# A change to a kernel

A Trainium2 kernel in raw Bass. Each change is traced through the code before it is run; then its result is given, and at the end why.

## The kernel

This version passes the check below. Parts that the changes do not touch are left out, as marked.

~~~python
from contextlib import ExitStack
import concourse.bass as bass
from concourse import mybir
F32 = mybir.dt.float32
F32R = mybir.dt.float32r
U32 = mybir.dt.uint32
I32 = mybir.dt.int32
ACT = mybir.ActivationFunctionType
ALU = mybir.AluOpType
AX = mybir.AxisListType
P = 128
B, T, D = 2, 2048, 256
KD = D // P
# ... lines 14 to 19 left out
GNORM = 16.0
E0, NE = 14, 16
IN0, SH0, IN1 = 176, 352, 96
NB, NB1 = 80, 48
HM, PH, NST = 48, 64, 128
# ... lines 25 to 63 left out
    act.activation(out, x, ACT.Ln, bias=eps).then_inc(ph[name + "_ln"], 1)
    need(act, ph, **{name + "_ln": 1})
    act.activation(out, out, ACT.Exp, scale=-0.5).then_inc(ph[name], 1)
# ... lines 67 to 73 left out
        bank = ctx.enter_context(nc.psum_tensor("bank", [P, 8, TS], F32))
        tab = sb("tab", [P, TABLE_W])
        def col(name):
            a, b = _cols[name]
            return tab[:, a:b]
# ... lines 79 to 178 left out
def layer0(nc, pool, bank, xT, gla_w, gla_wo, ffn0, m_dram, ffn_dram, wi_dram, wo_dram, acc_dram, moe0, rows_dram,
           sorted_dram, disp, swdge, col, colk):
    G = B * NS
    NF = ffn0.shape[0]
    NX = -(-SH0 // P)
    NT = NF + NX
    NG = G * NJ
    MLP, RF = MLP_W, 3
    with ExitStack() as own:
# ... lines 188 to 192 left out
        small = sb("small", [P, 2])
        x = sb("x", [P, KD, TS])
        zeros = sb("zeros", [P, D])
        ph = Phase(nc, pool)
# ... lines 197 to 219 left out
        ln = sb("ln", [P, 2, TS])
        r2 = sb("r2", [P, TS])
        xn = sb("xn", [P, 3, KD, TS])
        base = sb("base", [P, 3, KD, TS])
        h = sb("h", [P, KD, TS])
        h_hi, h_lo = sb("h_hi", [P, KD, TS], F32R), sb("h_lo", [P, KD, TS], F32R)
        rt = router_tiles(sb, "rt0_")
        v = sb("v", [P, 2, NJ, D])
        sgate = sb("sgate", [P, 2, KD, TS])
        g_l, g_m, cum, rest, eb, enb = (sb(n, [P, TS]) for n in ("g_l", "g_m", "cum", "rest", "eb", "enb"))
        qe, ke, kl = sb("qe", [P, TS]), sb("ke", [P, TS]), sb("kl", [P, TS])
# ... lines 231 to 240 left out
        hs, xo = sb("hs", [P, KD, TS]), sb("xo", [P, KD, TS])
# ... lines 242 to 244 left out
        f_hi, f_lo = sb("f_hi0", [P, KD, TS], F32R), sb("f_lo0", [P, KD, TS], F32R)
# ... lines 246 to 249 left out
        ph = Phase(nc, pool)
# ... lines 251 to 253 left out
        def done(eng, name, g, per=1):
            if g >= 0:
                eng.wait_ge(ph[name], (g + 1) * per)
        def has(g):
            return 0 <= g < G
# ... lines 259 to 266 left out
        def split_of(k, i):
            n = k * PER + i
            return n if 0 <= k and n < SPLITS else None
# ... lines 270 to 277 left out
        BEATS = range(-1, G + 2)
        with nc.Block(no_gpsimd_drain=True) as block:
            @block.sync
            def _(sp):
                def fetch(n):
# ... lines 283 to 296 left out
                    else:
                        sp.dma_start(s_raw[:], m_dram[n - NT, :, 0:MP_CS]).then_inc(ph["s_raw"], 16)
                def keep(n):
# ... lines 300 to 304 left out
                    else:
                        sp.dma_start(wi_dram[n - NT], s_out[:, 0:2 * MP_IN].bitcast(F32)).then_inc(ph["s_kept"], 16)
                        sp.dma_start(wo_dram[n - NT], s_out[:, 2 * MP_IN:2 * MP_IN + MP_OUT].bitcast(F32)).then_inc(ph["s_kept"], 16)
# ... lines 308 to 317 left out
                for k in BEATS:
# ... lines 319 to 335 left out
                    if not has(f):
                        keep(split_of(k, 1))
                        fetch(split_of(k, 2))
                        keep(split_of(k, 2))
                        fetch(split_of(k, 3))
                        keep(split_of(k, 3))
                    else:
                        for t in range(NT):
                            hidden_weights(f, t)
                            if t == 2:
                                keep(split_of(k, 1))
                                fetch(split_of(k, 2))
# ... lines 348 to 354 stand in the diff
                sp.dma_start(acc_dram[bb, :, :, ts], base[:, (G - 1) % 3]).then_inc(ph[f"kept{(G - 1) % 3}"], 16)
                for r in range(3):
                    done(sp, f"kept{r}", (G - 1 - r) // 3, 16)
# ... lines 358 to 360 left out
            def _(pe):
                def scores(c, j):
                    if j == 0:
                        done(pe, "evac", c - 2)
                        done(pe, "ke", c)
# ... lines 366 to 383 left out
                def outputs(c, j):
                    done(pe, "am", c * NJ + j)
                    for u in range(2):
                        n = 2 * j + u
                        done(pe, "state", c * NC0 + n - 1)
                        for gr in range(2):
# ... lines 390 to 392 left out
                            for q in range(4):
                                hh = 4 * gr + q
                                i = pe.matmul(o[q * HV:(q + 1) * HV, :], v[ROWS[u], c % 2, j, hh * HV:(hh + 1) * HV],
# ... lines 396 to 407 stand in the diff
                            i = pe.matmul(bank[:, 5, j * 2 * E0:(j + 1) * 2 * E0], xn[:, a % 3, k, j * P:(j + 1) * P],
                                          colk("router0")[:, k, :], start=k == 0, stop=k == KD - 1)
                    i.then_inc(ph["logits"], 1)
                def query_key(a):
                    done(pe, "h_lo", a)
                    done(pe, "ln_out", a)
                    done(pe, "um", (a - 1) * NC0 + NC0 - 1)
                    done(pe, "r2_ln", a - 2)
# ... lines 416 to 424 left out
                def token_rows(a):
# ... lines 426 to 428 left out
                    for j in range(NJ):
                        for k in range(KD):
                            o = (j % 2) * D + k * P
                            i = pe.transpose(bank[:, 4 + j // 2, o:o + P], xn[:, a % 3, k, j * P:(j + 1) * P], col("ident"))
                    i.then_inc(ph["xt"], 1)
                def ranks():
                    done(pe, "pick", G - 1)
                    done(pe, "sgate", G - 1)
                    done(pe, "su2", (G - 3) * NT + NT - 1)
                    n = NG * E0
                    pick = pick_all[:].rearrange("p g e -> p (g e)")
                    pe.matmul(bank[:, 4, 0:n], col("causal128"), pick, start=True, stop=True)
                    pe.matmul(bank[:, 5, 0:n], col("mean"), pick, start=True, stop=True).then_inc(ph["ranks"], 1)
                def values(a):
                    done(pe, "x_tok", a)
                    for j in range(NJ):
                        o = bank[:, 4 + j // 2, (j % 2) * D:(j % 2) * D + D]
                        for k in range(KD):
                            js = slice(j * P, j * P + P)
                            i = mm3(pe, o, (h_hi[:, k, js], h_lo[:, k, js]), (w_hi[:, k, 512:768], w_lo[:, k, 512:768]),
                                    k == 0, k == KD - 1)
                    i.then_inc(ph["v_ps"], 1)
                def output_gate(a):
                    done(pe, "v", a)
                    for n in range(KD):
                        for k in range(KD):
                            cs = slice(256 + n * P, 256 + n * P + P)
                            i = mm3(pe, bank[:, 4 + n, :], (w_hi[:, k, cs], w_lo[:, k, cs]),
                                    (h_hi[:, k, :], h_lo[:, k, :]), k == 0, k == KD - 1)
# ... lines 458 to 482 left out
                def down(f, t):
                    n = f * NT + t
                    done(pe, "u_lo", n)
                    if t == 0:
                        done(pe, "hr_ln", min(f + 1, G - 1))
                        done(pe, "evac", f - 1)
                    for m in range(KD):
                        o = 2 * KD * P + m * P
                        i = mm3(pe, bank[:, 6 + m, :], (fw[:, n % RF, o:o + P], fw[:, n % RF, MLP + o:MLP + o + P]),
                                (u_hi[:, n % 2, :], u_lo[:, n % 2, :]), t == 0, t == NT - 1)
                    i.then_inc(ph["down"], 1)
# ... lines 494 to 508 left out
                def variance(a):
# ... lines 510 to 512 left out
                    i.then_inc(ph["var"], 1)
                def second_square(c):
                    done(pe, "sqy", c)
                    done(pe, "kl", min(c + 1, G - 1))
                    for k in range(KD):
                        i = pe.matmul(bank[:, 3, :], col("mean"), xo[:, k, :], start=k == 0, stop=k == KD - 1)
                    i.then_inc(ph["yms"], 1)
                def turn(a):
                    done(pe, "kl", a)
                    done(pe, "y", a - 1)
# ... lines 523 to 542 stand in the diff
                        token_rows(a)
                    if has(c):
                        outputs(c, 2)
                        scores(c, 3)
                    if has(a):
                        values(a)
                    if has(c):
                        outputs(c, 3)
# ... lines 551 to 558 left out
                    for t in range(1, NT):
                        if has(f):
                            gate_up(f, t)
# ... lines 562 to 577 stand in the diff
                    done(act, name + "_ln", g)
                    act.activation(out, out, ACT.Exp, scale=-0.5).then_inc(ph[name], 1)
                def turned(c):
# ... lines 581 to 603 stand in the diff
                    split_in(act, n)
                    split_kept(act, n - 1)
                    w = MLP if n < NT else MP_IN
                    act.activation(s_out[:, 0:w], s_raw[:, 0:w], ACT.Copy).then_inc(ph["high"], 1)
                def tanh_gate(f, t):
                    n = f * NT + t
                    done(act, "fg", n)
                    done(act, "u_lo", n - 2)
                    act.activation(su[:, n % 2], bank[:, 4, :], ACT.Tanh, scale=0.5).then_inc(ph["th"], 1)
                def hidden_high(f, t):
                    n = f * NT + t
                    done(act, "su2", n)
                    done(act, "down", n - 2)
                    act.activation(u_hi[:, n % 2], su[:, n % 2], ACT.Copy).then_inc(ph["u_hi"], 1)
                def high_part(out, src):
                    return act.activation(out, src, ACT.Copy)
                for k in BEATS:
                    a, c, f = k, k - 1, k - 2
                    if has(a):
                        done(act, "rank_ps", a)
                        done(act, "gk_ps", a - 1)
                        done(act, "klt_ps", a - 1)
                        act.activation(lowrank, bank[0:LR, 4, :], ACT.Copy).then_inc(ph["rank"], 1)
                        done(act, "logits", a)
# ... lines 628 to 646 stand in the diff
                                       bank[:, 4:6, :].rearrange("p j d -> p (j d)"), ACT.Copy).then_inc(ph["v"], 1)
                    high(split_of(k, 1))
                    if has(c):
                        done(act, "o_ps", c * NC0 + NC0 - 1)
                        done(act, "onorm", c - 1, 2)
                        for gr in range(2):
                            act.activation(by_chunk(hs[:, gr, :]), heads_out(gr), ACT.Square).then_inc(ph["sqo"], 1)
                    if has(a):
# ... lines 655 to 723 stand in the diff
                    if n == 0:
                        done(pl, "qe", c)
                    done(pl, "a_ps", (c * NC0 + n - 4) // 2)
                    pl.tensor_tensor(qb[:, n % 4], qe[:, n * CH:(n + 1) * CH].unsqueeze(1).broadcast_to([P, H0, CH]),
                                     col("headmask").unsqueeze(2).broadcast_to([P, H0, CH]), ALU.mult).then_inc(ph["qb"], 1)
                def fetch_rows(n):
                    if n == 0:
                        done(pl, "rows", G - 1, 16)
                        done(pl, "rank_ps", G - 1)
                        done(pl, "h_hi", G - 1)
# ... lines 734 to 753 left out
                for k in BEATS:
                    a, c = k, k - 1
                    if has(a):
                        done(pl, "xn", a)
                        done(pl, f"kept{a % 3}", a // 3 - 1, 16)
                        pl.tensor_tensor(base[:, a % 3], x[:], xn[:, a % 3], ALU.add).then_inc(ph["base"], 1)
# ... lines 760 to 783 left out
            def _(dve):
# ... lines 785 to 794 left out
                def core(c, j):
# ... lines 796 to 801 left out
                    for u, o in ((0, bank[:, 7, 0:D]), (1, bank[:, 2, 0:D])):
                        n = 2 * j + u
                        done(dve, "u_ps", c * NC0 + n)
                        done(dve, "state", c * NC0 + n - 2)
                        dve.tensor_tensor(um[:, u], o, col("bdmask"), ALU.mult).then_inc(ph["um"], 1)
# ... lines 807 to 824 stand in the diff
                    dve.tensor_tensor(h_lo[:], h[:], h_hi[:].bitcast(F32), ALU.subtract).then_inc(ph["h_lo"], 1)
                def second_norm(f):
                    done(dve, "r2", f)
# ... lines 828 to 833 stand in the diff
                def wide(t):
                    return t.broadcast_to([P, NJ, E0])
                def route(a):
                    lg = bank[:, 5, 0:NJ * 2 * E0].rearrange("p (j e) -> p j e", j=NJ)
                    done(dve, "rgate", a)
                    dve.scalar_tensor_tensor(rt["one"][:, :, 0:E0], rt["gate"][:], 1.0, lg[:, :, E0:2 * E0],
                                             ALU.add, ALU.mult).then_inc(ph["gated"], 1)
                    done(dve, "gated", a)
                    dve.scalar_tensor_tensor(rt["lg"][:, :, 0:E0], rt["one"][:, :, 0:E0], 0.5, lg[:, :, 0:E0],
# ... lines 843 to 847 left out
                    dve.tensor_reduce(rt["m"][:, :, 0:1], rt["bi"][:, :, 0:E0], AX.X, ALU.max).then_inc(ph["rmax"], 1)
                    done(dve, "rmax", a)
                    dve.tensor_tensor(rt["sh"][:, :, 0:E0], rt["bi"][:, :, 0:E0], wide(rt["m"][:, :, 0:1]), ALU.subtract)\
                        .then_inc(ph["shifted"], 1)
                def choose(a):
                    done(dve, "rexp", a)
                    dve.tensor_reduce(rt["m"][:, :, 1:2], rt["ex"][:, :, 0:E0], AX.X, ALU.add).then_inc(ph["rsum"], 1)
                    done(dve, "rsum", a)
                    dve.reciprocal(rt["m"][:, :, 2:3], rt["m"][:, :, 1:2]).then_inc(ph["rrec"], 1)
# ... lines 857 to 862 left out
                    dve.tensor_tensor(rt["sh"][:, :, 0:E0], rt["pr"][:, :, 0:E0],
                                      col("scale0").unsqueeze(1).broadcast_to([P, NJ, E0]), ALU.mult).then_inc(ph["scaled"], 1)
                    done(dve, "biased", a)
                    for j in range(NJ):
                        dve.max(rt["top"][:, j, :], rt["bi"][:, j, 0:E0]).then_inc(ph["top"], 1)
                    done(dve, "top", a, NJ)
                    for j in range(NJ):
                        dve.max_index(rt["idx"][:, j, :], rt["top"][:, j, :], rt["bi"][:, j, 0:E0]).then_inc(ph["idx"], 1)
                    done(dve, "idx", a, NJ)
                    dve.tensor_copy(rt["idf"][:], rt["idx"][:]).then_inc(ph["idf"], 1)
# ... lines 873 to 876 left out
                    dve.tensor_tensor(one, io, wide(rt["idf"][:, :, 0:1]), ALU.is_equal).then_inc(ph["hot"], 1)
                    dve.tensor_tensor(pick, io, wide(rt["idf"][:, :, 1:2]), ALU.is_equal).then_inc(ph["hot"], 1)
# ... lines 879 to 882 left out
                    dve.scalar_tensor_tensor(comb, rt["sh"][:, :, 0:E0], 1.0, pick, ALU.add, ALU.mult).then_inc(ph["comb"], 1)
# ... lines 884 to 906 left out
                def decay_sum(a):
# ... lines 908 to 913 left out
                    dve.tensor_tensor_scan(cum[:], col("scan64"), g_m[:], 0.0, ALU.mult, ALU.add).then_inc(ph["cum"], 1)
# ... lines 915 to 917 left out
                    dve.tensor_tensor(rest[:].rearrange("p (c t) -> p c t", c=NC0),
                                      c3[:, :, CH - 1:CH].broadcast_to([P, NC0, CH]), c3, ALU.subtract).then_inc(ph["rest"], 1)
                def out_norm(c):
                    done(dve, "hr", c)
                    done(dve, "yms", c - 1)
                    done(dve, "rows", min(c + 1, G - 1), 16)
                    for gr in range(2):
                        dve.tensor_tensor(by_chunk(xo[:, gr, :]), heads_out(gr), by_chunk(hs[:, gr, :]), ALU.mult)\
                            .then_inc(ph["onorm"], 1)
                    done(dve, "onorm", c, 2)
                    dve.scalar_tensor_tensor(xo[:], xo[:], small[:, 0:1], sgate[:, c % 2], ALU.mult, ALU.mult).then_inc(ph["og"], 1)
                def out_low(c):
                    done(dve, "og_hi", c)
                    done(dve, "gla_ps", c - 1)
                    dve.tensor_tensor(og_lo[:], xo[:], og_hi[:].bitcast(F32), ALU.subtract).then_inc(ph["og_lo"], 1)
                def keys(a):
# ... lines 934 to 940 left out
                    dve.tensor_tensor(kl[:], bank[:, 3, :], rest[:], ALU.mult).then_inc(ph["kl"], 1)
                    done(dve, "enb", a)
                    dve.tensor_tensor(ke[:], bank[:, 3, :], enb[:], ALU.mult).then_inc(ph["ke"], 1)
                def hidden(f, t):
                    n = f * NT + t
                    done(dve, "th", n)
                    dve.scalar_tensor_tensor(su[:, n % 2], su[:, n % 2], 1.0, bank[:, 4, :], ALU.add, ALU.mult).then_inc(ph["su"], 1)
                    done(dve, "su", n)
                    done(dve, "fu", n)
                    dve.scalar_tensor_tensor(su[:, n % 2], su[:, n % 2], 0.5, bank[:, 5, :], ALU.mult, ALU.mult).then_inc(ph["su2"], 1)
                def hidden_low(f, t):
                    n = f * NT + t
                    done(dve, "u_hi", n)
                    done(dve, "down", n - 2)
                    dve.tensor_tensor(u_lo[:, n % 2], su[:, n % 2], u_hi[:, n % 2].bitcast(F32), ALU.subtract).then_inc(ph["u_lo"], 1)
                def attention_sum(c):
# ... lines 957 to 959 left out
                    dve.tensor_tensor(y[:], bank[:, 0:2, :], xn[:, c % 3], ALU.add).then_inc(ph["y"], 1)
                    dve.tensor_tensor(base[:, c % 3], bank[:, 0:2, :], base[:, c % 3], ALU.add).then_inc(ph["acc"], 1)
                def centre(a):
                    done(dve, "mean", a)
                    dve.tensor_tensor(xc[:], x[:], both(bank[:, 2, :]), ALU.subtract).then_inc(ph["xc"], 1)
                def scale_out(n):
                    if n is None or n < NT - 1:
                        return
                    if n == NT - 1:
                        done(dve, "low", n - 1)
                        dve.memset(s_raw[:], 0.0).then_inc(ph["s_zero"], 1)
                        return
                    split_in(dve, n)
                    split_kept(dve, n - 1)
                    dve.tensor_scalar(s_out[:, 2 * MP_IN:2 * MP_IN + MP_OUT].bitcast(F32), s_raw[:, MP_IN:MP_VEC],
# ... lines 975 to 1039 stand in the diff
    GU, HH, Q = 2 * IN0, IN0 // 2, 8
    NI2 = NI // 2
    with ExitStack() as own:
# ... lines 1043 to 1047 left out
        with ExitStack() as setup:
# ... lines 1049 to 1056 left out
            with nc.Block(no_gpsimd_drain=True) as block:
                @block.sync
                def _(sp):
                    for i in range(NI):
                        r = i % NI2 * Q
                        sp.dma_start(wd_raw[r:r + Q, :, i // NI2, :],
                                     moe0[i, 0:E0 * Q, 2 * KD * P:MLP_W].rearrange("(e f) d -> f e d", e=E0))\
                            .then_inc(ph[f"down{i // NI2}"], 16)
# ... lines 1065 to 1069 left out
                def _(act):
                    for i in range(NI):
                        act.wait_ge(ph[f"raw{i % RG}"], (i // RG + 1) * 16)
                        for k in range(KD):
                            act.activation(columns(gu_hi, i, k), tile_of(i, k), ACT.Copy).then_inc(ph["high"], 1)
                        if i in (2, 5):
                            h = i // 3
                            act.wait_ge(ph[f"down{h}"], NI2 * 16)
                            act.activation(wd_hi[:, :, h, :], wd_raw[:, :, h, :], ACT.Copy).then_inc(ph["down_high"], 1)
                @block.vector
                def _(dve):
                    for i in range(NI):
                        dve.wait_ge(ph["high"], 2 * (i + 1))
# ... lines 1083 to 1090 left out
        with ExitStack() as blocks:
# ... lines 1092 to 1095 left out
            h_hi, h_lo = sb("h_hi", [HH, 2, 2, P], F32R, blocks), sb("h_lo", [HH, 2, 2, P], F32R, blocks)
# ... lines 1097 to 1099 left out
            def done(eng, name, n):
                if n >= 0:
                    eng.wait_ge(ph[name], n + 1)
            def has(n):
                return 0 <= n < NB
            def rows(n):
                return slice(n * P, (n + 1) * P)
            BEATS = range(-2, NB + 3)
            with nc.Block(no_gpsimd_drain=True) as block:
# ... lines 1109 to 1126 left out
                def _(pe):
# ... lines 1128 to 1152 left out
                    def down(n):
# ... lines 1154 to 1178 left out
                def _(act):
                    def high(n):
                        done(act, "xt", n)
                        done(act, "gu", n - 2)
                        act.activation(x_hi[:, n % 2].rearrange("p k t -> p (k t)"), bank[:, XT + n % 2, 0:D], ACT.Copy)\
                            .then_inc(ph["x_hi"], 1)
# ... lines 1185 to 1188 left out
                    def hidden_high(n):
                        done(act, "ht", n)
                        done(act, "out", n - 2)
                        act.activation(h_hi[:, n % 2].rearrange("p q t -> p (q t)"), bank[0:HH, HT + n % 2, 0:D], ACT.Copy, scale=0.5)\
                            .then_inc(ph["h_hi"], 1)
# ... lines 1194 to 1208 left out
                def _(dve):
# ... lines 1210 to 1220 left out
                    def hidden_low(n):
                        done(dve, "h_hi", n)
                        dve.scalar_tensor_tensor(h_lo[:, n % 2].rearrange("p q t -> p (q t)"), bank[0:HH, HT + n % 2, 0:D], 0.5,
                                                 h_hi[:, n % 2].rearrange("p q t -> p (q t)").bitcast(F32), ALU.mult, ALU.subtract)\
                            .then_inc(ph["h_lo"], 1)
# ... lines 1226 to 1233 left out
def front(nc, pool, bank, wbc, acc_dram, rows_out, sorted_dram, f_dram, a_drams, ea_drams, dec_dram, disp, disp1, swdge,
          st, x_all, col, colk):
    G = B * NS
    NG = NS * NJ
    with ExitStack() as own:
# ... lines 1239 to 1241 left out
        neg_a, small = sb("neg_a", [HM, 2]), sb("small", [P, 1])
        zeros = sb("zeros", [P, D])
        ph = Phase(nc, pool)
# ... lines 1245 to 1263 left out
        RA = 3
        acc = sb("acc", [P, RA, KD, TS])
# ... lines 1266 to 1268 left out
        ln = sb("ln", [P, 2, TS])
        xn = sb("xn", [P, 2, KD, TS])
        hm = sb("hm", [P, KD, TS])
        f_hi, f_lo = sb("f_hi", [P, KD, TS], F32R), sb("f_lo", [P, KD, TS], F32R)
        b_feat = sb("b_feat", [P, TS])
        q = sb("dt_q", [HM, 12, TS])
        absz, ez, u, lnu, d, corr, ru, mx, dt, adt, a_log, rest = (q[:, i, :] for i in range(12))
        ends = sb("dt_ends", [HM, NJ])
        rt = router_tiles(sb, "rt_")
        one_all, pick_all, comb_all = (sb(n, [P, G * NJ, NE]) for n in ("one_all", "pick_all", "comb_all"))
        count, numbers, found = sb("count", [P, 5, NE]), sb("numbers", [P, 2, NB1]), sb("found", [P, 2, NG])
        ph = Phase(nc, pool)
        def done(eng, name, g, per=1):
            if g >= 0:
                eng.wait_ge(ph[name], (g + 1) * per)
        def has(g):
            return 0 <= g < G
# ... lines 1286 to 1295 left out
        BEATS = range(G + 2)
        SCATTER = {NS + 2: (0, 5), NS + 3: (5, 10), NS + 4: (10, NG)}
        with nc.Block(no_gpsimd_drain=True) as block:
# ... lines 1299 to 1331 left out
            def _(pe):
# ... lines 1333 to 1346 left out
                def logits(c):
                    done(pe, "xn", c)
                    done(pe, "tok", c - 2)
                    for j in range(NJ):
                        for k in range(KD):
                            i = pe.matmul(bank[:, 3, j * NE:(j + 1) * NE], xn[:, c % 2, k, j * P:(j + 1) * P],
                                          colk("router1")[:, k, :], start=k == 0, stop=k == KD - 1)
                    i.then_inc(ph["logits"], 1)
# ... lines 1355 to 1390 left out
                def scores(c):
                    done(pe, "c_feat", c)
                    for j in range(NJ):
                        o = c * TS + j * P
                        i = pe.matmul(bank[:, 4, j * P:(j + 1) * P], b_feat[:, j * P:(j + 1) * P],
                                      st["c_feat"][:, o:o + P], start=True, stop=True)
                    i.then_inc(ph["cb_ps"], 1)
# ... lines 1398 to 1548 left out
                        dve.tensor_tensor(rt["sh"][:], rt["lg"][:], wide(rt["m"][:, :, 0:1]), ALU.subtract).then_inc(ph["shifted"], 1)
# ... lines 1550 to 1589 left out
                        dve.tensor_tensor(xn[:, a % 2], xc[:], both(ln[:, 1, :]), ALU.mult).then_inc(ph["xn"], 1)
# ... lines 1591 to 1617 left out
                        dve.tensor_tensor(rt["sh"][:], rt["pr"][:], wide(rt["m"][:, :, 0:1]), ALU.mult).then_inc(ph["scaled"], 1)
# ... lines 1619 to 1624 left out
                        dve.tensor_tensor(comb, rt["sh"][:], pick, ALU.mult).then_inc(ph["comb"], 1)
# ... lines 1626 to 1645 left out
def experts1(nc, pool, bank, moe1, sorted_dram, rows_out, acc_dram, disp1, swdge, x_all, col):
    G = B * NS
    NI = moe1.shape[0]
    GU, HH, Q = 2 * IN1, IN1, 8
    N = B * NB1
    NG = NS * NJ
    with ExitStack() as own:
# ... lines 1653 to 1686 left out
                            act.activation(columns(gu_hi, i, k), tile_of(i, k), ACT.Copy).then_inc(ph["high"], 1)
# ... lines 1688 to 1700 left out
        h_hi, h_lo = sb("h_hi", [HH, 2, P], F32R), sb("h_lo", [HH, 2, P], F32R)
        y = sb("y", [P, RO, D])
        acc = sb("acc", [P, 2, KD, TS])
# ... lines 1704 to 1706 left out
        ph = Phase(nc, pool)
        def done(eng, name, n, per=1):
            if n >= 0:
                eng.wait_ge(ph[name], (n + 1) * per)
        def has(n):
            return 0 <= n < N
# ... lines 1713 to 1717 left out
        BEATS = range(-2, N + 3)
# ... lines 1719 to 1724 left out
        with nc.Block(no_gpsimd_drain=True) as block:
# ... lines 1726 to 1761 left out
            def _(pe):
# ... lines 1763 to 1785 left out
                def down(n):
                    done(pe, "h_lo", n)
                    done(pe, "y", n - 1)
                    e = expert[n]
                    o = bank[:, OUT, 0:D]
                    a, b = h_hi[:, n % 2, :], h_lo[:, n % 2, :]
                    w, v = (t[:, bass.ds(e, 1), :].rearrange("p o d -> p (o d)") for t in (wd_hi, wd_lo))
                    pe.matmul(o, a, w, start=True, stop=False)
                    pe.matmul(o, a, v, start=False, stop=False)
                    pe.matmul(o, b, w, start=False, stop=True).then_inc(ph["out"], 1)
# ... lines 1796 to 1820 left out
            def _(act):
                def high(n):
                    done(act, "xt", n)
                    done(act, "gu", n - 2)
                    act.activation(x_hi[:, n % 2].rearrange("p k t -> p (k t)"), bank[:, IN + n % 2, 0:D], ACT.Copy)\
                        .then_inc(ph["x_hi"], 1)
# ... lines 1827 to 1830 left out
                def hidden_high(n):
                    done(act, "ht", n)
                    done(act, "out", n - 2)
                    act.activation(h_hi[:, n % 2], bank[0:HH, HT, 0:P], ACT.Copy, scale=0.5).then_inc(ph["h_hi"], 1)
# ... lines 1835 to 1885 left out
            def _(dve):
# ... lines 1887 to 1897 left out
                def hidden_low(n):
                    done(dve, "h_hi", n)
                    dve.scalar_tensor_tensor(h_lo[:, n % 2], bank[0:HH, HT, 0:P], 0.5, h_hi[:, n % 2].bitcast(F32),
                                             ALU.mult, ALU.subtract).then_inc(ph["h_lo"], 1)
# ... lines 1902 to 1934 left out
def ssm(nc, pool, bank, m_dram, wi_dram, wo_dram, a_drams, ea_drams, dec_dram, acc_dram, f_dram, outT, st, col):
    with ExitStack() as own:
# ... lines 1937 to 1939 left out
        G = B * NS
        N, R, HALF = G * NCT, 3, NCT // 2
# ... lines 1942 to 1963 left out
        acc = sb("acc", [P, KD, TS])
        X, Z, XT, INTRA, INTER, UPD, OUT = 1, 0, 2, 3, 4, 5, 6
        ph = Phase(nc, pool)
        def done(eng, name, g, per=1):
            if g >= 0:
                eng.wait_ge(ph[name], (g + 1) * per)
        def landed(eng, name, g, per=16):
            eng.wait_ge(ph[f"{name}{g % R}"], (g // R + 1) * per)
        def has(g):
            return 0 <= g < N
# ... lines 1974 to 1979 left out
        BEATS = range(N + 6)
        LAST = NCT - 1
        with nc.Block(no_gpsimd_drain=True) as block:
# ... lines 1983 to 2045 left out
            def _(pe):
# ... lines 2047 to 2055 left out
                def scores(g):
                    done(pe, "mm", g)
                    done(pe, "x_tok", g)
                    done(pe, "t2", g - 1)
                    for j in range(NJ):
                        for h in range(2):
                            i = pe.matmul(bank[h * PH:(h + 1) * PH, INTRA, chunk(j)], x_tok[:, j, h * PH:(h + 1) * PH],
                                          mm[:, h, chunk(j)], start=True, stop=True)
                    i.then_inc(ph["intra"], 1)
# ... lines 2065 to 2124 left out
            def _(act):
# ... lines 2126 to 2138 left out
                def differences(g, h):
# ... lines 2140 to 2143 left out
                    for j in range(NJ):
                        i = act.activation(mt[:, h, chunk(j)], a_wide[:, g % R, h, chunk(j)], ACT.Relu,
                                           bias=a_tok[:, s * NJ + j, 2 * t + h:2 * t + h + 1], scale=-1.0)
# ... lines 2147 to 2190 left out
            def _(pl):
# ... lines 2192 to 2205 left out
                def outputs(g):
                    done(pl, "t2", g)
                    done(pl, "t1", g)
                    done(pl, "ys", g - 1)
                    done(pl, "yz", g - 1)
                    pl.tensor_tensor(y[:], t1[:], t2[:, g % 2], ALU.add).then_inc(ph["y"], 1)
                    done(pl, "y", g)
                    done(pl, "zs", g)
                    done(pl, "out", g - 2)
                    pl.tensor_tensor(yz[:, g % 2], y[:], zs[:, g % NS], ALU.mult).then_inc(ph["yz"], 1)
# ... lines 2216 to 2232 left out
            def _(dve):
# ... lines 2234 to 2269 left out
                def scan(g):
# ... lines 2271 to 2279 left out
                    for j in range(NJ):
# ... lines 2281 to 2286 left out
                        for h in range(2):
                            hs = slice(h * PH, (h + 1) * PH)
# ... lines 2289 to 2395 left out
    for routed, shared, down in (("wg", "sg", False), ("wu", "su", False), ("wd", "sd", True)):
# ... lines 2397 to 2422 left out
~~~

## The check

Each version is built for the chip and then run in the instruction-level simulator with its race detector on. The run must end, and the outputs must be finite and agree with the reference within bounds. A version can fail by a data race, a semaphore race, a deadlock, NaN or inf, wrong values, a read of memory that it has not written, or a refusal by the build. The simulator fills memory that was never written with NaN and refuses most reads of bytes that still belong to an earlier tile.

## Change 1, to the kernel above

~~~diff
--- before.py
+++ after.py
@@ -348,7 +348,7 @@
                             if t == 4:
                                 keep(split_of(k, 2))
                                 fetch(split_of(k, 3))
-                            if t == 7:
+                            if t == 8:
                                 keep(split_of(k, 3))
                 bb, ts = at(G - 1)
                 done(sp, "evac", G - 1)
@@ -396,12 +396,13 @@
                                               am[ROWS[u], hh, :], start=False, stop=True,
                                               tile_position=(u * CH, q * HV))
                         i.then_inc(ph["o_ps"], 1)
-                def first_products(a):
+                def rank(a):
                     done(pe, "su2", (a - 3) * NT + NT - 1)
                     done(pe, "h", a, KD)
                     for k in range(KD):
                         i = pe.matmul(bank[0:LR, 4, :], colk("gk1")[:, k, :], h[:, k, :], start=k == 0, stop=k == KD - 1)
                     i.then_inc(ph["rank_ps"], 1)
+                def logits(a):
                     done(pe, "xn", a)
                     for j in range(NJ):
                         for k in range(KD):
@@ -523,20 +524,23 @@
                     for j in range(NJ):
                         i = pe.transpose(bank[:, 0, j * P:(j + 1) * P], kl[:, j * P:(j + 1) * P], col("ident"))
                     i.then_inc(ph["klt_ps"], 1)
-                for k in BEATS:
+                for k in range(-1, G + 3):
                     a, c, f = k, k - 1, k - 2
+                    if has(a):
+                        rank(a)
+                    if has(f - 1):
+                        down(f - 1, NT - 1)
+                    if has(a):
+                        logits(a)
                     if has(c):
                         scores(c, 0)
-                    if has(a):
-                        first_products(a)
-                    if has(c):
-                        outputs(c, 0)
-                        scores(c, 1)
                     if has(a):
                         decay_gate(a)
                     if a == G:
                         ranks()
                     if has(c):
+                        outputs(c, 0)
+                        scores(c, 1)
                         outputs(c, 1)
                         scores(c, 2)
                     if has(a):
@@ -562,16 +566,14 @@
                             down(f, t - 1)
                         if t == 2 and has(c):
                             attention_out(c)
-                        if t == 3 and has(a + 1):
+                        if t == 2 and has(a + 1):
                             mean(a + 1)
-                        if t == 4 and has(c):
+                        if t == 5 and has(c):
                             second_square(c)
-                        if t == 4 and has(a + 1):
+                        if t == 5 and has(a + 1):
                             variance(a + 1)
                     if has(a):
                         turn(a)
-                    if has(f):
-                        down(f, NT - 1)
             @block.scalar
             def _(act):
                 def exp_of(out, name, g):
@@ -581,23 +583,20 @@
                     done(act, "klt_ps", c)
                     done(act, "u_ps", (c - 1) * NC0 + NC0 - 1)
                     act.activation(klt[:].rearrange("p j k -> p (j k)"), bank[:, 0, :], ACT.Copy).then_inc(ph["klt"], 1)
-                def norms(a, f):
-                    if has(a):
-                        done(act, "var", a)
-                        done(act, "h", a - 1, KD)
-                        done(act, "xn", a - 1)
-                        act.activation(ln[:, 0, :], bank[:, 2, :], ACT.Ln, bias=small[:, 1:2], scale=1.0 + 1e-6).then_inc(ph["rr_ln"], 1)
-                        act.activation(ln[:, 1, :], bank[:, 2, :], ACT.Ln, bias=col("eps5")).then_inc(ph["ln_out"], 1)
-                    if has(f):
-                        done(act, "yms", f)
-                        done(act, "h2", f - 1, KD)
-                        act.activation(r2[:], bank[:, 3, :], ACT.Ln, bias=col("eps6")).then_inc(ph["r2_ln"], 1)
-                    if has(a):
-                        exp_of(ln[:, 0, :], "rr", a)
-                        done(act, "ln_out", a)
-                        act.activation(ln[:, 1, :], ln[:, 1, :], ACT.Exp, scale=-0.5).then_inc(ph["rstd"], 1)
-                    if has(f):
-                        exp_of(r2[:], "r2", f)
+                def first_logs(a):
+                    done(act, "var", a)
+                    done(act, "h", a - 1, KD)
+                    done(act, "xn", a - 1)
+                    act.activation(ln[:, 0, :], bank[:, 2, :], ACT.Ln, bias=small[:, 1:2], scale=1.0 + 1e-6).then_inc(ph["rr_ln"], 1)
+                    act.activation(ln[:, 1, :], bank[:, 2, :], ACT.Ln, bias=col("eps5")).then_inc(ph["ln_out"], 1)
+                def first_roots(a):
+                    exp_of(ln[:, 0, :], "rr", a)
+                    done(act, "ln_out", a)
+                    act.activation(ln[:, 1, :], ln[:, 1, :], ACT.Exp, scale=-0.5).then_inc(ph["rstd"], 1)
+                def second_log(f):
+                    done(act, "yms", f)
+                    done(act, "h2", f - 1, KD)
+                    act.activation(r2[:], bank[:, 3, :], ACT.Ln, bias=col("eps6")).then_inc(ph["r2_ln"], 1)
                 def high(n):
                     if n is None:
                         return
@@ -628,19 +627,26 @@
                         lg = bank[:, 5, 0:NJ * 2 * E0].rearrange("p (j e) -> p j e", j=NJ)
                         done(act, "gated", a - 1)
                         act.activation(rt["gate"][:], lg[:, :, E0:2 * E0], ACT.Tanh, scale=0.5).then_inc(ph["rgate"], 1)
-                    high(split_of(k, 0))
-                    if has(a):
-                        done(act, "shifted", a)
-                        act.activation(rt["ex"][:, :, 0:E0], rt["sh"][:, :, 0:E0], ACT.Exp).then_inc(ph["rexp"], 1)
                         done(act, "gk_ps", a)
                         done(act, "gs", a - 1)
                         act.activation(g_l[:], bank[:, 4, :], ACT.Abs, bias=col("gk_b")).then_inc(ph["absz"], 1)
                         done(act, "absz", a)
                         act.activation(g_l[:], g_l[:], ACT.Exp, scale=-1.0).then_inc(ph["e1"], 1)
+                        done(act, "shifted", a)
+                        act.activation(rt["ex"][:, :, 0:E0], rt["sh"][:, :, 0:E0], ACT.Exp).then_inc(ph["rexp"], 1)
+                        done(act, "e1", a)
+                        act.activation(g_l[:], g_l[:], ACT.Ln, bias=1.0).then_inc(ph["l1"], 1)
+                    high(split_of(k, 0))
+                    if has(a):
                         done(act, "xt", a)
                         done(act, "yms", a - 2)
                         act.activation(xo[:].rearrange("p k t -> p (k t)"),
                                        bank[:, 4:6, :].rearrange("p j d -> p (j d)"), ACT.Copy).then_inc(ph["x_tok"], 1)
+                        done(act, "cum", a)
+                        done(act, "ke", a - 1)
+                        act.activation(enb[:], cum[:], ACT.Exp, scale=-1.0 / GNORM).then_inc(ph["enb"], 1)
+                        done(act, "rest", a)
+                        act.activation(rest[:], rest[:], ACT.Exp, scale=1.0 / GNORM).then_inc(ph["el"], 1)
                         done(act, "v_ps", a)
                         done(act, "o_ps", (a - 2) * NC0 + NC0 - 1)
                         act.activation(v[:, a % 2].rearrange("p j d -> p (j d)"),
@@ -655,69 +661,65 @@
                         done(act, "gate_ps", a)
                         done(act, "og", a - 2)
                         act.activation(sgate[:, a % 2], bank[:, 4:6, :], ACT.Tanh, scale=0.5).then_inc(ph["tgate"], 1)
-                    if has(f):
-                        tanh_gate(f, 0)
                     if has(c):
                         done(act, "hms", c)
                         act.activation(hs[:], bank[:, 6:8, :], ACT.Ln, bias=col("eps6")).then_inc(ph["hr_ln"], 1)
                     if has(a):
-                        done(act, "e1", a)
-                        act.activation(g_l[:], g_l[:], ACT.Ln, bias=1.0).then_inc(ph["l1"], 1)
-                    if has(c):
-                        exp_of(hs[:], "hr", c)
-                    if has(a):
-                        done(act, "cum", a)
                         done(act, "state", (a - 1) * NC0 + NC0 - 1)
                         done(act, "qe", a - 1)
                         act.activation(eb[:], cum[:], ACT.Exp, scale=1.0 / GNORM).then_inc(ph["eb"], 1)
+                    if has(c):
+                        exp_of(hs[:], "hr", c)
                     if has(f):
-                        hidden_high(f, 0)
-                    if has(f):
-                        tanh_gate(f, 1)
+                        tanh_gate(f, 0)
                     if has(c):
                         done(act, "og", c)
                         done(act, "gla_ps", c - 1)
                         high_part(og_hi[:], xo[:]).then_inc(ph["og_hi"], 1)
-                    if has(a):
-                        done(act, "ke", a - 1)
-                        act.activation(enb[:], cum[:], ACT.Exp, scale=-1.0 / GNORM).then_inc(ph["enb"], 1)
-                        done(act, "rest", a)
-                        act.activation(rest[:], rest[:], ACT.Exp, scale=1.0 / GNORM).then_inc(ph["el"], 1)
                     if has(f):
+                        hidden_high(f, 0)
+                        tanh_gate(f, 1)
                         hidden_high(f, 1)
                     high(split_of(k, 2))
                     for t in range(2, NT):
                         if has(f):
                             tanh_gate(f, t)
-                        if t == 3 and has(f):
+                        if t == 6 and has(c):
+                            exp_of(r2[:], "r2", c)
+                        if t == 7 and has(a + 1):
+                            first_roots(a + 1)
+                        if t == 4 and has(f):
                             if has(a):
                                 done(act, "gate_ps", a)
                                 done(act, "qk", a)
                             high_part(h_hi[:], xn[:, f % 3]).then_inc(ph["s_hi"], 1)
                         if t == 6:
                             high(split_of(k, 3))
+                        if has(f):
+                            hidden_high(f, t)
                         if t == 4 and has(c):
                             done(act, "y", c)
                             act.activation(xo[:], y[:], ACT.Square).then_inc(ph["sqy"], 1)
-                        if t == 4 and has(a + 1):
+                        if t == 3 and has(a + 1):
                             done(act, "xc", a + 1)
                             done(act, "var", a)
                             act.activation(sq[:], xc[:], ACT.Square).then_inc(ph["sq"], 1)
-                        if has(f):
-                            hidden_high(f, t)
+                        if t == 5 and has(c):
+                            second_log(c)
+                        if t == 6 and has(a + 1):
+                            first_logs(a + 1)
+                        if t == 7 and has(c):
+                            done(act, "h2", c, KD)
+                            done(act, "fu", (c - 1) * NT + NF - 1)
+                            high_part(f_hi[:], y[:]).then_inc(ph["f_hi"], 1)
                     if has(a):
                         turned(a)
-                    norms(a + 1, c)
                     if has(a + 1):
                         done(act, "h", a + 1, KD)
                         done(act, "gate_ps", a)
                         done(act, "qk", a)
                         done(act, "fu", f * NT + NT - 1)
                         high_part(h_hi[:], h[:]).then_inc(ph["h_hi"], 1)
-                    if has(c):
-                        done(act, "h2", c, KD)
-                        done(act, "fu", (c - 1) * NT + NF - 1)
-                        high_part(f_hi[:], y[:]).then_inc(ph["f_hi"], 1)
             @block.gpsimd
             def _(pl):
                 def masked(c, n):
@@ -807,18 +809,20 @@
                         if u == 0:
                             advance(c, n)
                 def first_norm(a):
+                    done(dve, "rank_ps", a - 1)
+                    done(dve, "h_hi", a - 1)
+                    done(dve, "h_lo", a - 1)
                     done(dve, "rr", a)
-                    done(dve, "rank_ps", a - 1)
-                    done(dve, "h_lo", a - 1)
                     for k in range(KD):
                         dve.scalar_tensor_tensor(h[:, k, :], xc[:, k, :], col("norm1")[:, k:k + 1], ln[:, 0, :],
                                                  ALU.mult, ALU.mult).then_inc(ph["h"], 1)
-                def normalized(a):
                     done(dve, "rstd", a)
                     done(dve, "base", a - 3)
                     done(dve, "xt", a - 3)
                     done(dve, "s_hi", a - 3)
+                    done(dve, "s_lo", a - 3)
                     dve.tensor_tensor(xn[:, a % 3], xc[:], both(ln[:, 1, :]), ALU.mult).then_inc(ph["xn"], 1)
+                def first_low(a):
                     done(dve, "h_hi", a)
                     done(dve, "gate_ps", a - 1)
                     done(dve, "fu", (a - 3) * NT + NT - 1)
@@ -828,6 +832,7 @@
                     for k in range(KD):
                         dve.scalar_tensor_tensor(y[:, k, :], y[:, k, :], col("ffn_norm")[:, k:k + 1], r2[:],
                                                  ALU.mult, ALU.mult).then_inc(ph["h2"], 1)
+                def second_low(f):
                     done(dve, "f_hi", f)
                     done(dve, "fu", (f - 1) * NT + NF - 1)
                     dve.tensor_tensor(f_lo[:], y[:], f_hi[:].bitcast(F32), ALU.subtract).then_inc(ph["f_lo"], 1)
@@ -975,65 +980,67 @@
                                       s_raw[:, MP_VEC + 6:MP_VEC + 7], 0.5, ALU.mult, ALU.mult).then_inc(ph["s_wo"], 1)
                 for k in BEATS:
                     a, c, f = k, k - 1, k - 2
-                    scale_out(split_of(k, 0))
-                    if has(c):
-                        core(c, 1)
+                    if has(c):
+                        core(c, 0)
                     if has(a):
                         route(a)
-                    if has(a):
                         gate_min(a)
                     if a == G:
                         place()
                     if has(c):
+                        core(c, 1)
+                    if has(a):
+                        first_low(a)
+                    scale_out(split_of(k, 0))
+                    if has(c):
                         core(c, 2)
+                    if has(a):
+                        decay_sum(a)
                     if has(c):
                         core(c, 3)
                         advance(c, NC0 - 1)
+                    scale_out(split_of(k, 1))
                     if has(a):
                         gate_product(a)
-                        choose(a)
+                    if has(c):
+                        out_norm(c)
                     if has(f):
                         hidden(f, 0)
-                    if has(a):
-                        decay_sum(a)
-                    scale_out(split_of(k, 1))
-                    if has(c):
-                        out_norm(c)
+                    if has(c):
+                        out_low(c)
                     if has(f):
                         hidden_low(f, 0)
-                        hidden(f, 1)
-                    if has(c):
-                        out_low(c)
                     if has(a):
                         keys(a)
                     if has(f):
+                        hidden(f, 1)
                         hidden_low(f, 1)
                     scale_out(split_of(k, 2))
                     for t in range(2, NT):
                         if has(f):
                             hidden(f, t)
-                        if t == 3 and has(f):
+                        if t == 4 and has(f):
                             done(dve, "s_hi", f)
                             dve.tensor_tensor(h_lo[:], xn[:, f % 3], h_hi[:].bitcast(F32), ALU.subtract).then_inc(ph["s_lo"], 1)
                         if t == 6:
                             scale_out(split_of(k, 3))
+                        if has(f):
+                            hidden_low(f, t)
+                        if t == 2 and has(a + 1):
+                            centre(a + 1)
                         if t == 3 and has(c):
                             attention_sum(c)
-                        if has(f):
-                            hidden_low(f, t)
-                        if t == 3 and has(a + 1):
-                            centre(a + 1)
+                        if t == 5 and has(a):
+                            choose(a)
+                        if t == 6 and has(c):
+                            second_norm(c)
+                        if t == 7 and has(a + 1):
+                            first_norm(a + 1)
+                        if t == 7 and has(c):
+                            second_low(c)
                     if has(f):
                         done(dve, "down", f * NT + NT - 1)
                         dve.tensor_tensor(base[:, f % 3], bank[:, 6:8, :], base[:, f % 3], ALU.add).then_inc(ph["evac"], 1)
-                    if has(a + 1):
-                        first_norm(a + 1)
-                    if has(a):
-                        core(a, 0)
-                    if has(a + 1):
-                        normalized(a + 1)
-                    if has(c):
-                        second_norm(c)
         ph.clear()
 def experts(nc, pool, bank, moe0, sorted_dram, out_dram, disp, col):
     NI = moe0.shape[0]
~~~

### Trace

1. Hunks in order.
 - SP: `keep(split_of(k, 3))` moves from t 7 to t 8 (s_out, DRAM stores).
 - PE: `first_products` splits into `rank` (bank 4) and `logits` (bank 5). Beats extend to `range(-1, G + 3)`. `down(f - 1, NT - 1)` (banks 6, 7) moves to the next beat's head. `decay_gate` and `ranks` move ahead of `outputs(c, 0)`. `mean` goes t 3→2; `second_square` and `variance` go t 4→5 (banks 2, 3).
 - ACT: `norms` splits into `first_logs`, `first_roots` and `second_log`, placed at t 5 to 7. The gk, Ln, enb, el and eb work moves earlier. s_hi goes t 3→4, sq goes to t 3, f_hi goes to t 7.
 - DVE: `normalized` joins `first_norm`, and `first_low` and `second_low` become separate. `core(a, 0)` at a beat's end becomes `core(c, 0)` at the next beat's start. `centre` goes t 3→2, ahead of `attention_sum` at t 3. `choose` moves to t 5, `decay_sum` earlier, s_lo to t 4, and the norms to t 6 and 7.

2. Does the keep at t 8 run? `NX = -(-SH0 // P)` gives ceil(352/128) = 3, and NT = NF + 3. NF comes from `ffn0.shape[0]`, which is not printed. NF = 6 gives NT = 9 and t = 8 is the last trip; NF = 5 would skip it. The printed lines do not settle this. s_hi behind `tanh_gate(f, 4)` likewise needs NF of at least 5.

3. Can the late `down` deadlock? In beat k, PE issues `rank(k)`, which waits h(k). DVE makes h(k) in beat k-1 at t 7, before its end-of-beat wait `done(dve, "down", f * NT + NT - 1)` for f = k-3. PE then issues `down(k-3, NT-1)`, whose u_lo came from DVE's last trip. evac(k-3) follows, and `scores(c, 0)` waits evac(c-2) = evac(k-3). There is no cycle. At the extra beat k = G+2, f-1 = G-1, so the last tile's down is issued; `has(a)` and `has(c)` are false.

4. Head of a middle beat, k = 4 (a 4, c 3, f 2). PE: rank(4), down(1, last), logits(4) after xn(4), scores(3, 0), decay_gate(4). ACT: copies rank, makes rgate, absz, e1, then waits shifted(4). DVE: core(3, 0), needing scores(3, 0), then route(4), needing rgate(4). Each is earlier on its producer. DVE's `decay_sum` follows core(3, 2) and needs l1, issued by ACT before x_tok. ACT's enb waits cum after x_tok, and x_tok needs only `token_rows`, which PE issues after scores(3, 2). This closes as far as printed; the waits at lines 426 to 428 are left out.

5. Tail of the same beat. ACT sq(5) at t 3 needs xc(5), which DVE makes at t 2. sqy(3) at t 4 needs y(3), DVE t 3. PE's t 5 squares need sq and sqy. ACT's `second_log` at t 5 needs yms. The r2 exp is at ACT t 6, then second_norm at DVE t 6. first_logs is at t 6, first_roots at t 7, first_norm at DVE t 7. f_hi at ACT t 7 needs h2 from t 6, and second_low follows it. No cycle appears.

6. Is bank 2 safe when `scores(c, 0)` puts u products there? The reader before it is ACT's pair of Ln's of var(a). logits(a) precedes scores on PE and waits xn(a), which follows rstd, which waits ln_out. Closed. At a = G there is no new var.

7. Is bank 3 safe? `second_square(c)` waits kl, but `ke` reads bank 3 after kl. It also waits sqy(c), which follows y(c). `attention_sum` is issued after `keys(a)` on the DVE queue, a strict FIFO by the Trainium skill's TensorE page. Closed.

8. h and h_hi: `first_norm(a + 1)` waits rank_ps, h_hi and h_lo of a before rewriting h. s_hi waits gate_ps and qk of a, and h_hi(a+1) waits the last fu of f. xn's slot now also waits s_lo(a-3). Closed.

9. rt tiles: `choose(a)` at t 5 still lies between route(a) and route(a+1). rexp(a+1) waits shifted(a+1), issued after choose(a), so rt["ex"] is not overwritten early. ranks at k = G waits pick(G-1), made in beat G-1. Closed.

10. Banks 0 and 1: `attention_sum(c)` has two DVE reads of `bank[:, 0:2, :]`. The first increments y; the second, into base, increments acc. PE then overwrites bank 0 in `turn(a)`:
 `done(pe, "kl", a)`, `done(pe, "y", a - 1)`, then `pe.transpose(bank[:, 0, ...], ...)`.
 Only y(c) is awaited, not acc(c). What orders the second read before the transposes?

11. Middle beat, k = 4: f = 2 exists. DVE issues acc(3) at t 3, then hidden and hidden_low(2, 4). PE's down(2, 4) waits u_lo for that tile, before turn(4). So acc is ordered through u_lo. Closed for beats with f.

12. Beat k = 1: a = 1, c = 0, f = -1. `has(f)` and `has(f - 1)` are false, so PE issues no gate_up and no down. PE waits from attention_out(0) on:
 - mean(2) at t 2, before DVE's centre(2);
 - second_square(0): sqy(0), which ACT releases after y(0), and kl(1), made earlier in `keys(1)`;
 - variance(2): its left-out body is three lines, 510 to 512, room for a wait plus loop and matmul; the natural wait is sq(2), which follows xc(2);
 - turn(1): kl(1) and y(0).

13. Before the change, at k = 1, DVE issued `attention_sum(0)` at t 3 and `centre(2)` after it in the same trip. xc(2) therefore came after acc(0), and sq(2) then variance(2) carried that order to PE. After the change, centre(2) is at t 2 and attention_sum(0) at t 3, so xc(2) precedes acc(0) and the chain says nothing about it. choose(1), second_norm(0) and first_norm(2) come after acc, but PE waits none of their results before turn(1); rank(2) waits h(2) only in the next beat.

14. So in beat 1 DVE's acc read of banks 0 and 1 and PE's transposes into bank 0 have no semaphore path between them. y's increment belongs to the preceding instruction and does not report acc's completion. The Trainium skill's PSUM page treats a TensorE write against a VectorE read of one bank and quadrant as a collision, and asks for a semaphore guard by bank. By time, the Square and the fp32 matmuls likely let acc finish first, so values would probably be right; that is no ordering.

15. Other beats: at k = 0 c is absent; at k = G and later there is no turn. The unordered pair occurs only at k = 1, on every schedule.

16. Forecast: no cycle was found, and the ring and scratch reuse closes where printed. Removing the xc-after-acc order leaves turn(1) racing acc(0) on bank 0, which a race detector should report first. The residual doubts are variance's left-out wait and NT being at least 9.

Verdict before the run: it fails with a data race (chance of passing: 24 in 100).

### Result

The version failed with a data race.

~~~text
RaceCondition: Single-core race (core 0)
READ(l0_h_lo) without proper synchronization with prior op WRITE(l0_h_lo) which is DVE instruction #19, but this READ is only synchronized with DVE instructions through #18.
Prior Instruction I-5798 : DVE TensorTensor wait:S[sig73]>=1 out=[dt.float32r@l0_h_lo_set:[[1024, 128], [1, 1024]]] in=[dt.float32@l0_h_set:[[1024, 128], [1, 1024]], dt.float32@l0_h_hi_set:[[1024, 128], [1, 1024]]] op=AluOpType.subtract  update:S[sig33]++1
Current Instruction I-638 :  PE Matmult out=[dt.float32@bank_set+2048:[[4096, 128], [1, 256]]] in=[dt.float32r@l0_gw_hi_set+512:[[1536, 128], [1, 256]], dt.float32r@l0_h_lo_set:[[1024, 128], [1, 128]]] start_tensor_calc=False stop_tensor_calc=False tile_size=(128, 128) tile_position=(0, 0) 
~~~

## Trying a fix

`bank_set+2048` is bank 4 and `l0_gw_hi_set+512` starts `w_hi[:, k, 512:768]`, so the reader is `values`. It needs the DVE subtraction into `h_lo` (#19), but is ordered only after DVE #18. `values` waits only `x_tok`. Before the change DVE wrote `h_lo` ahead of `route(a)`; ACT waited `shifted` before `x_tok`, which carried that order to PE. The change puts `first_low(a)` after `route(a)`. In beat 0 no c exists, so no `outputs` wait on `state` replaces it. `query_key` waits `h_lo`, but nothing printed does so before `values`, the first reader and hence the place for the wait. The same kind of lost order, found in steps 10 to 14, leaves `turn(1)` unordered with `acc(0)`; it needs `acc`, which also covers `y`.

~~~diff
--- before.py
+++ after.py
@@ -443,4 +443,5 @@
                 def values(a):
                     done(pe, "x_tok", a)
+                    done(pe, "h_lo", a)
                     for j in range(NJ):
                         o = bank[:, 4 + j // 2, (j % 2) * D:(j % 2) * D + D]
@@ -521,5 +522,5 @@
                 def turn(a):
                     done(pe, "kl", a)
-                    done(pe, "y", a - 1)
+                    done(pe, "acc", a - 1)
                     for j in range(NJ):
                         i = pe.transpose(bank[:, 0, j * P:(j + 1) * P], kl[:, j * P:(j + 1) * P], col("ident"))
~~~

The first wait orders every product of `values` and the later `output_gate` after `first_low(a)`. DVE reaches that after `core(c, 1)` and `gate_min(a)`, whose PE producers precede `values`, so no cycle should arise. `acc` increments once per c, directly after `y`, so its count fits and `turn` gains no cyclic dependency. The left-out waits of `mean`, `token_rows` and `decay_sum` could still hide another lost order, which is the main remaining risk. Chance of passing: 77 in 100.

The patched version passed the check.

The run confirms that the two waits give a version that passes; it was not run on a chip. They cure the reported race and keep the change's new placement. `values` now waits for `first_low(a)`, and `turn` for one more DVE instruction, `acc`. In beats with f, step 11 already orders `acc`, so there the second wait adds nothing. No run tested the `turn` hunk alone, so its need is not proven.

## Why change 1 failed

Engines are ordered only by semaphores, as the Trainium skill's overview page has it, and a wait on a compute instruction's increment covers that instruction, the compute that its queue had done before it, and what these had waited for in turn, but no later instruction of that queue. The old position of the `h_lo` write lay inside what `shifted` covered; the new one does not. The same rule holds for `acc` behind `y`. A chip could read a stale `h_lo`, since that page calls unsynchronised access to the same memory a real hazard.

The trace in hindsight. The forecast of a data race was right but by a wrong cause: steps 10 to 15 blamed bank 0 in `turn`, while the report names `h_lo`. Step 8 checked the rewriting of `h` and `h_hi`, with `h_lo` only as a wait; no step looked for the first read of `h_lo` after `first_low` moved.

Step 16, "which a race detector should report first", is false: `values(0)` runs in beat 0, before `turn(1)`. Step 4, "x_tok needs only `token_rows`", is false: ACT also waits `yms` of a - 2.

Step 12 guessed at `variance`'s left-out wait. The second fault is likely real by the printed waits, but this rests on the left-out waits of `mean` and `variance`, and no run showed that fault by itself.

To carry over. When a producer is moved later on its queue, or an instruction whose increment carried its order is moved ahead of it, list every reader or later writer of the bytes that it touches. Check that each one's waits still reach the producer in every beat, the beats at the ends, where other stages are absent, included.
